# A change to a kernel

A Trainium2 kernel in Tile for eight cores. Each change is traced through the code before it is run; then its result is given, and at the end why.

## The kernel

This version passes the check below. Parts that the changes do not touch are left out, as marked.

~~~python
import numpy as np
from contextlib import ExitStack
from concourse import mybir, bass
from concourse.libnrt import PhysicalAddress, get_dma_mask_from_physical, logical_to_physical_core_id
from concourse.kernels.custom_comms.operand import DstId, remote_transfer
F32 = mybir.dt.float32
BF = mybir.dt.bfloat16
I32 = mybir.dt.int32
I16 = mybir.dt.int16
A = mybir.ActivationFunctionType
ALU = mybir.AluOpType
AX = mybir.AxisListType
PSUM = bass.MemoryType.PSUM
ET = mybir.EngineType
NG = 2
TG = 256
CAP = 64
NS = 8 * CAP
SAFE = 80.0
def input_shard_spec():
    return {"x": (("core_a", "core_b"), None, None, None)}
def bc(ap, axis, n):
    u = ap.unsqueeze(axis)
    shp = list(u.shape)
    shp[axis] = n
    return u.to_broadcast(shp)
def phys_of(arm, logical):
    return logical_to_physical_core_id(logical, arm.node_id_4, trn_type="TRN2")
def send(arm, dst_phys, remote_sem, src, dst, one=False):
    pa = PhysicalAddress.from_phys(dst_phys)
    mask = get_dma_mask_from_physical(arm.pa.phys, dst_phys)
    return remote_transfer(
        dst_ids=[DstId(rid=pa.rid, pnc=pa.pnc)],
        dma_engine_mask=mask & -mask if one else mask,
        remote_sem=remote_sem.sem, src=src, dst=dst)
def n_engines(src_phys, dst_phys):
    return bin(get_dma_mask_from_physical(src_phys, dst_phys)).count("1")
def kernel(tc, ins, outs):
    nc = tc.nc
    ins = {k: v[tuple(slice(None) for _ in v.shape)] for k, v in ins.items()}
    pid = nc.sync.partition_id()
    half = pid % 2
    GROUP = [list(range(8))]
    with ExitStack() as es:
        cp = es.enter_context(tc.tile_pool(name="const", bufs=1))
        wk = es.enter_context(tc.tile_pool(name="work", bufs=2))
        pp = es.enter_context(tc.tile_pool(name="pbuf", bufs=4))
        l0cm = tc.tile_pool(name="l0", bufs=1)
        lp = l0cm.__enter__()
        psS = es.enter_context(tc.tile_pool(name="psS", bufs=2, space=PSUM))
        psA = es.enter_context(tc.tile_pool(name="psA", bufs=2, space=PSUM))
        psG = es.enter_context(tc.tile_pool(name="psG", bufs=2, space=PSUM))
        es.enter_context(tc.manual_schedule(engines={ET.PE, ET.Activation, ET.DVE, ET.SP}))
        def S():
            return psS.tile([128, 2, 512], F32, name="S", tag="S")
        def ACC():
# ... lines 57 to 73 stand in the diff
        nc.sync.dma_start(out=wqkv_sb[:], in_=ins["L1_attn_w_qkv"].rearrange("(t p) c -> p t c", p=128))
        gns = cp.tile([128, 2], BF, name="gns")
        gnb = cp.tile([128, 2], BF, name="gnb")
        nc.sync.dma_start(out=gns[:], in_=ins["L1_attn_gn_scale"].rearrange("(t p) -> p t", p=128))
        nc.sync.dma_start(out=gnb[:], in_=ins["L1_attn_gn_bias"].rearrange("(t p) -> p t", p=128))
        bq_sb = cp.tile([1, 768], BF, name="bq_sb")
        nc.sync.dma_start(out=bq_sb[:], in_=ins["L1_attn_b_qkv"].unsqueeze(0))
        wp_sb = cp.tile([128, 2, 256], BF, name="wp_sb")
        nc.sync.dma_start(out=wp_sb[:], in_=ins["L1_attn_w_proj"].rearrange("(t p) c -> p t c", p=128))
        bp_sb = cp.tile([1, 256], BF, name="bp_sb")
        nc.sync.dma_start(out=bp_sb[:], in_=ins["L1_attn_b_proj"].unsqueeze(0))
        br_sb = cp.tile([1, 8], BF, name="br_sb")
        nc.sync.dma_start(out=br_sb[:], in_=ins["L1_ffn_br"].unsqueeze(0))
        wr_sb = cp.tile([128, 2, 8], BF, name="wr_sb")
        nc.sync.dma_start(out=wr_sb[:], in_=ins["L1_ffn_Wr"].rearrange("(t p) c -> p t c", p=128))
        b1_sb = cp.tile([8, 1024], BF, name="b1_sb")
        nc.sync.dma_start(out=b1_sb[:], in_=ins["L1_ffn_b1"])
        b2_sb = cp.tile([8, 256], BF, name="b2_sb")
        nc.sync.dma_start(out=b2_sb[:], in_=ins["L1_ffn_b2"])
        W1 = [cp.tile([128, 2, 1024], BF, name=f"w1_{e}") for e in range(8)]
        W2 = [cp.tile([128, 8, 256], BF, name=f"w2_{e}") for e in range(8)]
        def load_w1(e):
# ... lines 96 to 102 stand in the diff
        warm = cp.tile([128, 512], BF, name="warm")
        nc.vector.memset(warm[:], 0.0)
        onesb = cp.tile([128, 128], BF, name="onesb")
        nc.vector.memset(onesb[:], 1.0)
        quart = cp.tile([128, 1], BF, name="quart")
        nc.vector.memset(quart[:], 0.125)
        eps5 = cp.tile([128, 1], F32, name="eps5")
        nc.vector.memset(eps5[:], 1e-5)
        identb = cp.tile([128, 128], BF, name="identb")
# ... lines 112 to 119 stand in the diff
        nc.gpsimd.memset(mhalf[:], -0.5)
        jg = cp.tile([128, 16, 8], I32, name="jg")
        nc.gpsimd.iota(jg[:], pattern=[[8, 16], [0, 8]], base=0, channel_multiplier=-1)
        jgf = cp.tile([128, 128], F32, name="jgf")
# ... lines 124 to 132 stand in the diff
        nc.gpsimd.iota(iot[:], pattern=[[1, NS]], base=1, channel_multiplier=0)
        eid = cp.tile([128, 8], F32, name="eid")
        nc.gpsimd.iota(eid[:], pattern=[[1, 8]], base=0, channel_multiplier=0, allow_small_or_imprecise_dtypes=True)
        eoff4 = cp.tile([1, 2, 2, 8], BF, name="eoff4")
        nc.gpsimd.memset(eoff4[:], 0.0)
        nc.gpsimd.iota(eoff4[:, 1], pattern=[[0, 2], [CAP, 8]], base=0, channel_multiplier=0, allow_small_or_imprecise_dtypes=True)
        one4 = cp.tile([1, 2, 2, 8], BF, name="one4")
        nc.gpsimd.memset(one4[:], 0.0)
        nc.gpsimd.memset(one4[:, 1], 1.0)
        Ee = cp.tile([8, 8, CAP], F32, name="Ee")
# ... lines 143 to 158 stand in the diff
                mm(pw[:, i, 0:w], warm[:, 0:128], warm[:, 0:w], start=True, stop=True, skip_group_check=True)
        dummy(5)
        pt = GEN([128, 2, 64], BF)
        for k in range(2):
            nc.tensor.transpose(pt[:, k], wqk_sb[:, k * 128:(k + 1) * 128], identb[0:64, 0:64])
        wqT = cp.tile([128, 2, 4, 32], BF, name="wqT")
        wkT = cp.tile([128, 2, 4, 32], BF, name="wkT")
# ... lines 166 to 194 stand in the diff
                ib = 2 * ip + r
# ... lines 196 to 322 stand in the diff
        with tc.collective(replica_groups=GROUP, shared_outs=[hTp[:], stp[:]], sems=2) as cc:
            for arm in tc.SwitchCoreId([ET.Pool], n=512):
                peer = phys_of(arm, arm.logical ^ 1)
# ... lines 326 to 357 stand in the diff
        mm(gg[:, 0:4], Gm[:], stp[:], start=False, stop=True)
        gmu = cp.tile([128, 2, 2], F32, name="gmu")
        nc.vector.tensor_copy(gmu[:], ggv)
        gb_ = cp.tile([128, 2], F32, name="gb_")
        nc.vector.scalar_tensor_tensor(gb_[:], gmu[:, :, 0], -1.0, gmu[:, :, 0], op0=ALU.mult, op1=ALU.mult)
        gvar = cp.tile([128, 2], F32, name="gvar")
        nc.vector.tensor_tensor(gvar[:], gb_[:], gmu[:, :, 1], op=ALU.add)
        gl_ = cp.tile([128, 2], F32, name="gl_")
# ... lines 366 to 451 stand in the diff
        prowc = cp.tile([128, 2], F32, name="prowc")
        baseT = cp.tile([128, 2, 2, 512], BF, name="baseT")
        lb = cp.tile([128, 4, 8], F32, name="lb")
# ... lines 455 to 471 stand in the diff
                mm(pr[0:1, 0:256], vbc[:, k:k + 1], wp_sb[:, k], start=(k == 0), stop=False, skip_group_check=True)
            mm(pr[0:1, 0:256], onesb[0:1, 0:1], bp_sb[:], start=False, stop=True, skip_group_check=True)
            nc.vector.tensor_copy(prow[:], pr[0:1, 0:256])
            yield
            pc = GEN([128, 16])
            for c in range(2):
                for k in range(2):
                    mm(pc[:, c:c + 1], wp_sb[:, k, c * 128:(c + 1) * 128], vbc[:, k:k + 1], start=(k == 0), stop=False, skip_group_check=True)
                mm(pc[:, c:c + 1], bp_sb[0:1, c * 128:(c + 1) * 128], onesb[0:1, 0:1], start=False, stop=True, skip_group_check=True)
            nc.vector.tensor_copy(prowc[:], pc[:, 0:2])
            pwb = wk.tile([128, 2, 2, 8], BF, name="pwb")
            pwf = wk.tile([128, 2, 8], F32, name="pwf")
# ... lines 484 to 498 left out
            for nb in range(4):
                first = True
                for (i, j) in ((0, 0), (0, 1), (1, 0)):
                    for c in range(2):
                        mm(pl[:, nb], baseT[:, i, c, nb * 128:(nb + 1) * 128], wr2[:, j, c], start=first, stop=False, skip_group_check=True)
                        first = False
# ... lines 505 to 516 left out
            for h in range(2):
                gb2 = GEN([128, 2, 256])
                for i in range(2):
                    mm(gb2[:, i], E[:, (2 * h + i) * 128:(2 * h + i + 1) * 128], b2_sb[:], start=True, stop=True, skip_group_check=True)
                nc.vector.tensor_copy(b2bc[:, 2 * h:2 * h + 2], gb2[:])
                yield
        G = [dict(t=t) for t in range(NG)]
        for t in range(NG):
            G[t]["att"] = cp.tile([128, 2, 256], BF, name=f"att{t}")
            G[t]["attT"] = cp.tile([128, 2, 256], BF, name=f"attT{t}")
            G[t]["t2"] = cp.tile([128, 2, 256], F32, name=f"t2_{t}")
            G[t]["t2T"] = cp.tile([128, 2, 256], F32, name=f"t2T_{t}")
            G[t]["DT"] = cp.tile([128, 4, 256], BF, name=f"DT{t}")
            G[t]["ob"] = cp.tile([128, 2, 256], BF, name=f"ob{t}")
        l0cm.__exit__(None, None, None)
# ... lines 532 to 538 stand in the diff
            rc = wk.tile([128, 2, 4], F32, name="arc")
            nc.vector.reciprocal(rc[:], ov[:, :, :, 32])
            for nb in range(2):
                nc.vector.tensor_tensor(att[:, nb, g * 128:(g + 1) * 128].rearrange("p (h d) -> p h d", h=4), ov[:, nb, :, 0:32], bc(rc[:, nb], 2, 32), op=ALU.mult)
        def att_T(t, k):
            ga = GEN([128, 256], BF)
            for nb in range(2):
                nc.tensor.transpose(ga[:, nb * 128:(nb + 1) * 128], G[t]["att"][:, nb, k * 128:(k + 1) * 128], identb[:])
            nc.vector.tensor_copy(G[t]["attT"][:, k], ga[:])
        def front(t):
            d = G[t]
# ... lines 550 to 563 left out
            rs = wk.tile([128, 2], F32, name="frs")
# ... lines 565 to 622 left out
            xg = wk.tile([128, 2, NS], BF, name="xg")
# ... lines 624 to 630 left out
            else:
                nc.vector.tensor_copy(xg[:, 1], gs[1][:])
            d["xg"] = xg
            d["D"] = D
            yield
        def make_DT(t, eng):
            d = G[t]
            gd = GEN([128, 4, 256], BF)
            for sb in range(4):
                for nb in range(2):
                    nc.tensor.transpose(gd[:, sb, nb * 128:(nb + 1) * 128], d["D"][:, nb, sb * 128:(sb + 1) * 128], identb[:])
            if eng is nc.scalar:
# ... lines 643 to 674 stand in the diff
        def finish_group(t, gz):
            d = G[t]
            for c in range(2):
                nc.vector.tensor_tensor(d["ob"][:, c], gz[:, c], d["t2T"][:, c], op=ALU.add)
        steps = [(t, g, m) for t in range(NG) for g in range(2) for m in range(8)]
# ... lines 680 to 702 stand in the diff
                for _ in range(n):
                    yield
            yield from gen
        def late_norm(t, g, o):
            def gen():
                norm_group(t, g, o)
                yield
                if g == 0:
                    att_T(t, 0)
                    yield
            return gen()
        fill.append(prep())
        for i, (t, g, m) in enumerate(steps):
# ... lines 716 to 720 left out
            P = pp.tile([128, 4, TG], BF, name="P", tag="P")
            nc.scalar.activation(P[:].rearrange("p a b -> p (a b)"), pend[i][:].rearrange("p a b -> p (a b)"), A.Exp, scale=SCALE)
            if i + 2 < len(steps):
                pend.append(scores(i + 2))
            for h in range(4):
                for nb in range(2):
                    mm(ov[:, nb, h], P[:, h, nb * 128:(nb + 1) * 128], v1[:, m, 4 * g + h], start=(m == 0 and h == 0 and nb == 0), stop=(m == 7 and h == 3 and nb == 1), skip_group_check=True)
            if m == 7 and not (t == 1 and g == 1):
                fill.insert(0, late_norm(t, g, ov))
                if t == 0 and g == 1:
# ... lines 731 to 736 stand in the diff
            w2_pair(t, p, gy[:, 0:256], True)
            nc.vector.tensor_tensor(Ys[t][p][:], gy[:, 0:256], b2bc[:, p], op=ALU.add)
        def w1_pair(t, p):
            d = G[t]
# ... lines 741 to 776 stand in the diff
        next(f1)
        more_w2(1)
        next(f1)
        more_w2(1)
        next(f1)
        more_w2(4)
        w1_pair(1, 0)
        gz0 = GEN([128, 2, 256])
# ... lines 785 to 802 left out
        with tc.collective(replica_groups=GROUP, shared_outs=[every[:]], sems=14, stream="out") as cc:
            for t in range(NG):
                ob = G[t]["ob"]
                for arm in tc.SwitchCoreId([ET.Pool, ET.SP], n=512):
                    rank = arm.logical % 8
                    root = phys_of(arm, arm.logical - rank)
                    if rank:
                        cc.remote_dma_fused([send(arm, root, cc.sems[7 * t + rank - 1], ob[:], every[:, rank - 1, t])])
                    else:
                        if t == 0:
                            cc.wait_entry_barrier(synchronizes=[every[:]])
                        nc.sync.dma_start(out=ovw[:, 0, :, t * TG:(t + 1) * TG], in_=ob[:])
                        for r in (1, 2, 4, 5, 6, 3, 7):
                            cc.wait_inc(cc.sems[7 * t + r - 1], n_engines(phys_of(arm, arm.logical + r), root), acquire=[every[:, r - 1, t]])
                            lo = (r % 2) * 512 + t * TG
                            nc.sync.dma_start(out=ovw[:, r // 2, :, lo:lo + TG], in_=every[:, r - 1, t])
~~~

## The check

Each version is built for the chip and then run in the instruction-level simulator with its race detector on. The run must end, and the outputs must be finite and agree with the reference within bounds. A version can fail by a data race, a semaphore race, a deadlock, NaN or inf, wrong values, a read of memory that it has not written, or a refusal by the build. The simulator fills memory that was never written with NaN and refuses most reads of bytes that still belong to an earlier tile. Tile gives a tile its slot at its first write; tiles of one tag take their slots in the order in which the code first writes them, while other ready work may be reordered; a deadlock over slots is found when the kernel is built.

## Change 1, to the kernel above

~~~diff
--- before.py
+++ after.py
@@ -57,17 +57,23 @@
             return psA.tile([128, 512], F32, name="acc", tag="acc")
         def GEN(shape, dt=F32):
             return psG.tile(shape, dt, name="gen", tag="gen")
-        mm = nc.tensor.matmul
+        cols = [0.0]
+        def mm(out, lhsT, rhs, **kw):
+            n = 1
+            for d in rhs.shape[1:]:
+                n *= d
+            cols[0] += n * rhs.shape[0] / 128
+            nc.tensor.matmul(out, lhsT, rhs, **kw)
         nc.scalar.preload_act_table_set("natural_log_exp_and_others")
         wqk_sb = cp.tile([64, 256], BF, name="wqk_sb")
-        nc.scalar.dma_start(out=wqk_sb[0:32], in_=ins["L0_conv_wq"])
-        nc.scalar.dma_start(out=wqk_sb[32:64], in_=ins["L0_conv_wk"])
+        nc.sync.dma_start(out=wqk_sb[0:32], in_=ins["L0_conv_wq"])
+        nc.sync.dma_start(out=wqk_sb[32:64], in_=ins["L0_conv_wk"])
         x_sb = lp.tile([128, 2, 1024], BF, name="x_sb")
         xs = ins["x"][0].rearrange("(t p) h w -> p t (h w)", p=128)
         nc.sync.dma_start(out=x_sb[:, :, 0:512], in_=xs[:, :, bass.ds(half * 512, 512)])
         nc.sync.dma_start(out=x_sb[:, :, 512:1024], in_=xs[:, :, bass.ds(512 - half * 512, 512)])
         wv_sb = cp.tile([128, 2, 256], BF, name="wv_sb")
-        nc.scalar.dma_start(out=wv_sb[:], in_=ins["L0_conv_wv"].rearrange("(t p) c -> p t c", p=128))
+        nc.sync.dma_start(out=wv_sb[:], in_=ins["L0_conv_wv"].rearrange("(t p) c -> p t c", p=128))
         gam = cp.tile([128, 1], BF, name="gam")
         nc.scalar.dma_start(out=gam[:], in_=ins["L0_conv_gamma"].unsqueeze(0).to_broadcast([128, 1]))
         wqkv_sb = lp.tile([128, 2, 768], BF, name="wqkv_sb")
@@ -96,7 +102,8 @@
             nc.sync.dma_start(out=W1[e][:], in_=ins["L1_ffn_W1"][e].rearrange("(t p) h -> p t h", p=128))
         def load_w2(e):
             nc.sync.dma_start(out=W2[e][:], in_=ins["L1_ffn_W2"][e].rearrange("(t p) c -> p t c", p=128))
-        for e in range(7):
+        NEARLY = 5
+        for e in range(NEARLY):
             load_w1(e)
         jmp = cp.tile([128, 128], F32, name="jmp")
         nc.gpsimd.iota(jmp[:], pattern=[[1, 128]], base=0, channel_multiplier=-1, allow_small_or_imprecise_dtypes=True)
@@ -112,8 +119,6 @@
         nc.vector.tensor_scalar(identb[:], jmp[:], 0.0, None, op0=ALU.is_equal)
         identf = cp.tile([128, 128], F32, name="identf")
         nc.vector.tensor_scalar(identf[:], jmp[:], 0.0, None, op0=ALU.is_equal)
-        nonef = cp.tile([2, 128], F32, name="nonef")
-        nc.vector.memset(nonef[:], -1.0)
         v0 = lp.tile([128, 8, 257], BF, name="v0")
         nc.gpsimd.memset(v0[:, :, 256:257], 1.0)
         mhalf = cp.tile([128, 2], F32, name="mhalf")
@@ -124,9 +129,13 @@
         nc.gpsimd.tensor_copy(jgf[:], jg[:].rearrange("p a b -> p (a b)"))
         U = cp.tile([128, 128], BF, name="U")
         nc.gpsimd.tensor_scalar(U[:], jmp[:], 0.0, None, op0=ALU.is_gt)
-        wr3 = lp.tile([128, 2, 3, 256], BF, name="wr3")
-        for k in range(2):
-            nc.gpsimd.tensor_copy(wr3[:, k].rearrange("p t (h d) -> p t h d", h=8), wqkv_sb[:, k].rearrange("p (h t d) -> p t h d", h=8, t=3))
+        v1 = cp.tile([128, 8, 8, 33], BF, name="v1")
+        nc.gpsimd.memset(v1[:, :, :, 32:33], 1.0)
+        gnsf = cp.tile([128, 2], F32, name="gnsf")
+        nc.gpsimd.tensor_copy(gnsf[:], gns[:])
+        wru = lp.tile([128, 2, 3, 256], BF, name="wru")
+        for k in range(2):
+            nc.gpsimd.tensor_copy(wru[:, k].rearrange("p t (h d) -> p t h d", h=8), wqkv_sb[:, k].rearrange("p (h t d) -> p t h d", h=8, t=3))
         bq3 = cp.tile([1, 3, 256], BF, name="bq3")
         nc.gpsimd.tensor_copy(bq3[:].rearrange("p t (h d) -> p t h d", h=8), bq_sb[:].rearrange("p (h t d) -> p t h d", h=8, t=3))
         iot = cp.tile([128, NS], I16, name="iot")
@@ -143,16 +152,6 @@
         nc.gpsimd.iota(Ee[:], pattern=[[1, 8], [0, CAP]], base=0, channel_multiplier=-1, allow_small_or_imprecise_dtypes=True)
         E = cp.tile([8, NS], BF, name="E")
         nc.gpsimd.tensor_scalar(E[:], Ee[:].rearrange("p a b -> p (a b)"), 0.0, None, op0=ALU.is_equal)
-        v1 = cp.tile([128, 8, 8, 33], BF, name="v1")
-        nc.gpsimd.memset(v1[:, :, :, 32:33], 1.0)
-        hp_ = cp.tile([128, 4], F32, name="hp_")
-        nc.gpsimd.iota(hp_[:], pattern=[[32, 4]], base=0, channel_multiplier=-1, allow_small_or_imprecise_dtypes=True)
-        hlo = cp.tile([128, 4], F32, name="hlo")
-        nc.gpsimd.tensor_scalar(hlo[:], hp_[:], 0.0, None, op0=ALU.is_le)
-        hhi = cp.tile([128, 4], F32, name="hhi")
-        nc.gpsimd.tensor_scalar(hhi[:], hp_[:], -32.0, None, op0=ALU.is_gt)
-        hmask = cp.tile([128, 4], F32, name="hmask")
-        nc.gpsimd.tensor_tensor(hmask[:], hlo[:], hhi[:], op=ALU.mult)
         pw = S()
         def dummy(n, i=0, w=512):
             for _ in range(n):
@@ -166,29 +165,29 @@
         nc.vector.tensor_copy(wkT[:], bc(pt[:, :, 32:64], 2, 4))
         nc.vector.tensor_copy(wqT[:], bc(pt[:, :, 0:32], 2, 4))
         dummy(2)
+        qT0 = lp.tile([128, 1024], BF, name="qT0")
+        kT0 = lp.tile([128, 512], BF, name="kT0")
+        gk0 = ACC()
+        for k in range(2):
+            mm(gk0[:], wkT[:, k].rearrange("p a b -> p (a b)"), x_sb[:, k, 0:512], start=(k == 0), stop=(k == 1))
+        gq0 = ACC()
+        for k in range(2):
+            mm(gq0[:], wqT[:, k].rearrange("p a b -> p (a b)"), x_sb[:, k, 0:512], start=(k == 0), stop=(k == 1))
+        nc.scalar.copy(kT0[:], gk0[:])
+        for h in range(2):
+            nc.vector.tensor_copy(qT0[:, h * 256:(h + 1) * 256], gq0[:, h * 256:(h + 1) * 256])
         pt2 = GEN([128, 2, 256], BF)
         for k in range(2):
             for o in range(2):
                 nc.tensor.transpose(pt2[:, k, o * 128:(o + 1) * 128], wv_sb[:, o, k * 128:(k + 1) * 128], identb[:])
         wvT = cp.tile([128, 2, 256], BF, name="wvT")
         nc.scalar.copy(wvT[:], pt2[:])
-        dummy(1)
-        qT0 = lp.tile([128, 1024], BF, name="qT0")
-        kT0 = lp.tile([128, 512], BF, name="kT0")
-        gk0 = GEN([128, 512])
-        sa = S()
-        for k in range(2):
-            mm(gk0[:], wkT[:, k].rearrange("p a b -> p (a b)"), x_sb[:, k, 0:512], start=(k == 0), stop=(k == 1))
-        for k in range(2):
-            mm(sa[:, 1], wqT[:, k].rearrange("p a b -> p (a b)"), x_sb[:, k, 0:512], start=(k == 0), stop=(k == 1))
+        gq1 = GEN([128, 512])
+        for k in range(2):
+            mm(gq1[:], wqT[:, k].rearrange("p a b -> p (a b)"), x_sb[:, k, 512:1024], start=(k == 0), stop=(k == 1))
         gamf = cp.tile([128, 1], F32, name="gamf")
         nc.vector.tensor_copy(gamf[:], gam[:])
-        nc.vector.tensor_copy(kT0[:], gk0[:])
-        nc.scalar.copy(qT0[:, 0:512], sa[:, 1])
-        gq0 = ACC()
-        for k in range(2):
-            mm(gq0[:], wqT[:, k].rearrange("p a b -> p (a b)"), x_sb[:, k, 512:1024], start=(k == 0), stop=(k == 1))
-        nc.scalar.copy(qT0[:, 512:1024], gq0[:])
+        nc.vector.tensor_copy(qT0[:, 512:1024], gq1[:])
         def l0_scores(ip):
             s = S()
             for r in range(2):
@@ -196,127 +195,155 @@
                 rg = 32 * (ib % 4)
                 mm(s[:, r], qT0[rg:rg + 32, ib * 128:(ib + 1) * 128], kT0[rg:rg + 32, :], start=True, stop=True)
             return s
-        def l0_v(ip, eng):
+        def l0_v(ip):
             g = GEN([128, 2, 256])
             for r in range(2):
                 ib = 2 * ip + r
                 for k in range(2):
                     mm(g[:, r], x_sb[:, k, ib * 128:(ib + 1) * 128], wvT[:, k], start=(k == 0), stop=(k == 1))
-            if eng is nc.scalar:
-                nc.scalar.activation(v0[:, 2 * ip:2 * ip + 2, 0:256], g[:], A.Copy, scale=gamf[:])
-            else:
-                nc.vector.tensor_scalar(v0[:, 2 * ip:2 * ip + 2, 0:256], g[:], gamf[:], None, op0=ALU.mult)
-        sqq = lp.tile([128, 1024], BF, name="sqq")
-        sqk = lp.tile([128, 512], BF, name="sqk")
-        nc.vector.tensor_tensor(sqk[:], kT0[:], kT0[:], op=ALU.mult)
-        for ch in range(2):
-            nc.vector.tensor_tensor(sqq[:, ch * 512:(ch + 1) * 512], qT0[:, ch * 512:(ch + 1) * 512], qT0[:, ch * 512:(ch + 1) * 512], op=ALU.mult)
-        l0_v(0, nc.scalar)
-        l0_v(1, nc.scalar)
-        pn = ACC()
-        for b in range(4):
-            mm(pn[:, b:b + 1], sqk[:, b * 128:(b + 1) * 128], quart[:], start=True, stop=True, skip_group_check=True)
-        for b in range(8):
-            mm(pn[:, 4 + b:5 + b], sqq[:, b * 128:(b + 1) * 128], quart[:], start=True, stop=True, skip_group_check=True)
-        nmx = wk.tile([128, 2], F32, name="nmx")
-        nc.vector.tensor_reduce(nmx[:, 0:1], pn[:, 0:4], axis=AX.X, op=ALU.max)
-        nc.vector.tensor_reduce(nmx[:, 1:2], pn[:, 4:12], axis=AX.X, op=ALU.max)
-        Ss = [l0_scores(0)]
-        pn2 = ACC()
-        nc.tensor.transpose(pn2[0:2, 0:128], nmx[:], identf[:])
-        nm1 = wk.tile([2, 1], F32, name="nm1")
-        nc.vector.tensor_reduce(nm1[:], pn2[0:2, 0:128], axis=AX.X, op=ALU.max)
-        pn3 = ACC()
-        mm(pn3[:, 0:1], nonef[:], nm1[:], start=True, stop=True)
-        Ss.append(l0_scores(1))
-        shift0 = cp.tile([128, 1], F32, name="shift0")
-        nc.vector.tensor_scalar(shift0[:], pn3[:, 0:1], SAFE, 0.0, op0=ALU.add, op1=ALU.min)
-        l0_v(2, nc.vector)
-        l0_v(3, nc.vector)
+            nc.vector.tensor_scalar(v0[:, 2 * ip:2 * ip + 2, 0:256], g[:], gamf[:], None, op0=ALU.mult)
+        P0 = [pp.tile([128, 2, 512], BF, name="P", tag="P") for _ in range(4)]
+        os_ = [ACC(), ACC()]
+        def l0_exp(ip, s):
+            nc.scalar.activation(P0[ip][:], s[:], A.Exp)
+        def l0_pv(jb, ip):
+            for r in range(2):
+                ib = 2 * ip + r
+                mm(os_[jb][:, 0:257], P0[ip][:, r, jb * 128:(jb + 1) * 128], v0[:, ib], start=(ib == 0), stop=(ib == 7))
+        s0 = l0_scores(0)
+        l0_exp(0, s0)
+        l0_v(0)
+        s1 = l0_scores(1)
+        l0_exp(1, s1)
+        l0_v(1)
+        s2 = l0_scores(2)
+        l0_exp(2, s2)
+        l0_pv(0, 0)
+        l0_pv(1, 0)
+        l0_v(2)
+        s3 = l0_scores(3)
+        l0_exp(3, s3)
+        l0_pv(0, 1)
+        l0_pv(1, 1)
+        l0_v(3)
+        l0_pv(0, 2)
+        l0_pv(1, 2)
         xT = lp.tile([128, 4, 256], BF, name="xT")
         g = GEN([128, 4, 256], BF)
         for r in range(4):
             for k in range(2):
                 nc.tensor.transpose(g[:, r, k * 128:(k + 1) * 128], x_sb[:, k, r * 128:(r + 1) * 128], identb[:])
         nc.vector.tensor_copy(xT[:], g[:])
+        wr3 = cp.tile([128, 2, 3, 256], BF, name="wr3")
+        for k in range(2):
+            nc.vector.tensor_scalar(wr3[:, k], wru[:, k], gnsf[:, k:k + 1], None, op0=ALU.mult)
+        l0_pv(0, 3)
+        l0_pv(1, 3)
+        os_ += [GEN([128, 512]), GEN([128, 512])]
+        for jb in (2, 3):
+            for ip in range(4):
+                l0_pv(jb, ip)
         g1 = cp.tile([128, 128], F32, name="g1")
         nc.vector.tensor_scalar(g1[:], jgf[:], 0.0, 1.0 / 8192, op0=ALU.is_le, op1=ALU.mult)
         Gm = cp.tile([128, 128], F32, name="Gm")
         nc.vector.scalar_tensor_tensor(Gm[:], jgf[:], -8.0, g1[:], op0=ALU.is_gt, op1=ALU.mult)
-        gnsf = cp.tile([128, 2], F32, name="gnsf")
-        nc.vector.tensor_copy(gnsf[:], gns[:])
-        os_ = [ACC(), ACC(), GEN([128, 512]), GEN([128, 512])]
-        for ip in range(4):
-            P = pp.tile([128, 2, 512], BF, name="P", tag="P")
-            nc.scalar.activation(P[:], Ss[ip][:], A.Exp, bias=shift0[:])
-            if ip + 2 < 4:
-                Ss.append(l0_scores(ip + 2))
-            for jb in range(4):
-                for r in range(2):
-                    ib = 2 * ip + r
-                    mm(os_[jb][:, 0:257], P[:, r, jb * 128:(jb + 1) * 128], v0[:, ib], start=(ib == 0), stop=(ib == 7))
         t0 = lp.tile([128, 4, 256], F32, name="t0")
         t1b = lp.tile([128, 4, 256], BF, name="t1b")
         sqt = lp.tile([128, 4, 256], BF, name="sqt")
         base = cp.tile([128, 4, 256], F32, name="base")
-        sm = lp.tile([128, 4], F32, name="sm")
-        ss = lp.tile([128, 4], F32, name="ss")
-        den = lp.tile([128, 4], F32, name="den")
-        deni = lp.tile([128, 4], F32, name="deni")
         junk = lp.tile([128, 256], BF, name="junk")
+        sm, ss, den, deni, mean, msq, var, rl, rs, nm2, r1 = ([lp.tile([128, 2], F32, name=f"{n}{i}") for i in range(2)] for n in (
+            "sm", "ss", "den", "deni", "mean", "msq", "var", "rl", "rs", "nm2", "r1"))
+        def den_of(jb):
+            i, c = jb // 2, slice(jb % 2, jb % 2 + 1)
+            nc.vector.tensor_scalar(den[i][:, c], os_[jb][:, 256:257], 1e-30, None, op0=ALU.max)
+        def rec_of(jb):
+            i, c = jb // 2, slice(jb % 2, jb % 2 + 1)
+            nc.vector.reciprocal(deni[i][:, c], den[i][:, c])
+        def t0_of(jb):
+            i, c = jb // 2, slice(jb % 2, jb % 2 + 1)
+            nc.vector.scalar_tensor_tensor(t0[:, jb], os_[jb][:, 0:256], deni[i][:, c], xT[:, jb], op0=ALU.mult, op1=ALU.add, accum_out=sm[i][:, c])
+        def sq_of(jb):
+            i, c = jb // 2, slice(jb % 2, jb % 2 + 1)
+            nc.scalar.activation(junk[:], t0[:, jb], A.Square, accum_out=ss[i][:, c])
+        def mean_of(i):
+            nc.vector.tensor_scalar(mean[i][:], sm[i][:], 1.0 / 256, None, op0=ALU.mult)
+        def msq_of(i):
+            nc.vector.tensor_tensor(msq[i][:], mean[i][:], mean[i][:], op=ALU.mult)
+        def var_of(i):
+            nc.vector.scalar_tensor_tensor(var[i][:], ss[i][:], 1.0 / 256, msq[i][:], op0=ALU.mult, op1=ALU.subtract)
+        def rs_of(i):
+            nc.scalar.activation(rl[i][:], var[i][:], A.Ln, bias=eps5[:])
+            nc.scalar.activation(rs[i][:], rl[i][:], A.Exp, scale=-0.5)
+        def t1_of(jb):
+            i, c = jb // 2, slice(jb % 2, jb % 2 + 1)
+            nc.vector.tensor_scalar(t1b[:, jb], t0[:, jb], mean[i][:, c], rs[i][:, c], op0=ALU.subtract, op1=ALU.mult)
+        def sqt_of(jb):
+            nc.vector.tensor_tensor(sqt[:, jb], t1b[:, jb], t1b[:, jb], op=ALU.mult)
         pw = S()
-        def den_of(jb):
-            nc.vector.tensor_scalar(den[:, jb:jb + 1], os_[jb][:, 256:257], 1e-30, None, op0=ALU.max)
+        cst = S()
+        pm = cst[:, 0, 0:16]
+        pb = cst[:, 0, 16:22]
+        pwr = cst[:, 0, 32:48].rearrange("p (k e) -> p k e", k=2)
+        for k in range(2):
+            mm(pm[:, 0:8], onesb[:], wr_sb[:, k], start=(k == 0), stop=(k == 1), skip_group_check=True)
+        mm(pm[:, 8:16], onesb[0:1, :], br_sb[:], start=True, stop=True, skip_group_check=True)
+        dummy(2)
+        for g in range(2):
+            for t in range(3):
+                c = 3 * g + t
+                for k in range(2):
+                    mm(pb[:, c:c + 1], wru[:, k, t, g * 128:(g + 1) * 128], gnb[:, k:k + 1], start=(k == 0), stop=False, skip_group_check=True)
+                mm(pb[:, c:c + 1], bq3[0:1, t, g * 128:(g + 1) * 128], onesb[0:1, 0:1], start=False, stop=True, skip_group_check=True)
+        dummy(5)
         den_of(0)
         den_of(1)
-        nc.vector.reciprocal(deni[:, 0:1], den[:, 0:1])
-        for jb in range(4):
-            if jb + 2 < 4:
-                den_of(jb + 2)
-            if jb + 1 < 4:
-                nc.vector.reciprocal(deni[:, jb + 1:jb + 2], den[:, jb + 1:jb + 2])
-            nc.vector.scalar_tensor_tensor(t0[:, jb], os_[jb][:, 0:256], deni[:, jb:jb + 1], xT[:, jb], op0=ALU.mult, op1=ALU.add, accum_out=sm[:, jb:jb + 1])
-            nc.scalar.activation(junk[:], t0[:, jb], A.Square, accum_out=ss[:, jb:jb + 1])
-        mean = lp.tile([128, 4], F32, name="mean")
-        nc.vector.tensor_scalar(mean[:], sm[:], 1.0 / 256, None, op0=ALU.mult)
-        msq = lp.tile([128, 4], F32, name="msq")
-        nc.vector.tensor_tensor(msq[:], mean[:], mean[:], op=ALU.mult)
-        var = lp.tile([128, 4], F32, name="var")
-        nc.vector.scalar_tensor_tensor(var[:], ss[:], 1.0 / 256, msq[:], op0=ALU.mult, op1=ALU.subtract)
-        dummy(13)
-        rl = lp.tile([128, 4], F32, name="rl")
-        nc.scalar.activation(rl[:], var[:], A.Ln, bias=eps5[:])
-        rs = lp.tile([128, 4], F32, name="rs")
-        nc.scalar.activation(rs[:], rl[:], A.Exp, scale=-0.5)
-        nm2 = lp.tile([128, 4], F32, name="nm2")
-        nc.vector.scalar_tensor_tensor(nm2[:], mean[:], -1.0, rs[:], op0=ALU.mult, op1=ALU.mult)
-        nc.gpsimd.tensor_scalar(t1b[:, 3], t0[:, 3], mean[:, 3:4], rs[:, 3:4], op0=ALU.subtract, op1=ALU.mult)
-        nc.scalar.activation(t1b[:, 2], t0[:, 2], A.Identity, scale=rs[:, 2:3], bias=nm2[:, 2:3])
-        for i in range(2):
-            nc.vector.tensor_scalar(t1b[:, i], t0[:, i], mean[:, i:i + 1], rs[:, i:i + 1], op0=ALU.subtract, op1=ALU.mult)
-        for i in range(2):
-            nc.vector.tensor_tensor(sqt[:, i], t1b[:, i], t1b[:, i], op=ALU.mult)
+        rec_of(0)
+        rec_of(1)
+        t0_of(0)
+        sq_of(0)
+        t0_of(1)
+        sq_of(1)
+        den_of(2)
+        mean_of(0)
+        rec_of(2)
+        msq_of(0)
+        t0_of(2)
+        var_of(0)
+        sq_of(2)
+        rs_of(0)
+        den_of(3)
+        rec_of(3)
+        t0_of(3)
+        sq_of(3)
+        t1_of(0)
+        mean_of(1)
+        t1_of(1)
+        msq_of(1)
+        sqt_of(0)
+        var_of(1)
+        rs_of(1)
+        sqt_of(1)
+        t1_of(2)
+        t1_of(3)
         nc.scalar.activation(sqt[:, 2], t1b[:, 2], A.Square)
-        nc.vector.tensor_tensor(sqt[:, 3], t1b[:, 3], t1b[:, 3], op=ALU.mult)
-        r1 = lp.tile([128, 4], F32, name="r1")
-        nc.vector.tensor_scalar(r1[:], rs[:], 1.0, None, op0=ALU.add)
+        sqt_of(3)
         hTo = cp.tile([128, 1024], BF, name="hTo")
         hTp = cp.tile([128, 1024], BF, name="hTp")
         sto = cp.tile([128, 4], F32, name="sto")
         stp = cp.tile([128, 4], F32, name="stp")
         pst = ACC()
         gT_ = [GEN([128, 512], BF), GEN([128, 512], BF)]
-        order = (0, 1, 2, 3)
-        for jb in order:
+        def stat_mm(i, src, jb, first):
+            for k in range(2):
+                c = 2 * k + i
+                mm(pst[:, c:c + 1], src[:, jb, k * 128:(k + 1) * 128], onesb[:, 0:1], start=(first and k == 0), stop=(jb == 3), skip_group_check=True)
+        for jb in range(4):
             for k in range(2):
                 nc.tensor.transpose(gT_[k][:, jb * 128:(jb + 1) * 128], t1b[:, jb, k * 128:(k + 1) * 128], identb[:])
-        first = True
-        for (i, src) in ((0, t1b), (1, sqt)):
-            for jb in order:
-                for k in range(2):
-                    c = 2 * k + i
-                    mm(pst[:, c:c + 1], src[:, jb, k * 128:(k + 1) * 128], onesb[:, 0:1], start=first, stop=(jb == 3), skip_group_check=True)
-                    first = False
+            stat_mm(0, t1b, jb, jb == 0)
+        for jb in range(4):
+            stat_mm(1, sqt, jb, False)
         nc.vector.tensor_copy(sto[:], pst[:, 0:4])
         nc.scalar.copy(hTo[:, 0:512], gT_[0][:])
         nc.vector.tensor_copy(hTo[:, 512:1024], gT_[1][:])
@@ -326,32 +353,35 @@
                 cc.remote_dma_fused([send(arm, peer, cc.sems[0], sto[:], stp[:], one=True)])
                 cc.remote_dma_fused([send(arm, peer, cc.sems[1], hTo[:], hTp[:])])
             cc.wait_inc(cc.sems[0], 1, acquire=[stp[:]])
-            got = cc.wait_inc(cc.sems[1], 16, acquire=[hTp[:]])
+            cc.wait_inc(cc.sems[1], 16, acquire=[hTp[:]])
         gate = cp.tile([128, 4], F32, name="gate")
         nc.sync.dma_start(out=gate[:], in_=stp[:])
-        wrf = cp.tile([128, 2, 8], F32, name="wrf")
-        nc.vector.tensor_copy(wrf[:], wr_sb[:])
-        pm = GEN([128, 32])
-        for k in range(2):
-            mm(pm[:, 0:8], onesb[:], wr_sb[:, k], start=(k == 0), stop=(k == 1), skip_group_check=True)
-        mm(pm[:, 8:16], onesb[0:1, :], br_sb[:], start=True, stop=True, skip_group_check=True)
         dummy(2)
+        gw = GEN([128, 2, 256], BF)
+        for k in range(2):
+            for c in range(2):
+                nc.tensor.transpose(gw[:, c, k * 128:(k + 1) * 128], wp_sb[:, k, c * 128:(c + 1) * 128], identb[:])
+        dummy(4)
+        bqk = cp.tile([128, 6], F32, name="bqk")
+        nc.vector.tensor_copy(bqk[:], pb)
         cm = cp.tile([128, 8], F32, name="cm")
         nc.vector.tensor_scalar(cm[:], pm[:, 0:8], 1.0 / 256, None, op0=ALU.mult)
         brb = cp.tile([128, 8], F32, name="brb")
         nc.vector.tensor_copy(brb[:], pm[:, 8:16])
+        wpT = lp.tile([128, 2, 256], BF, name="wpT")
+        nc.scalar.copy(wpT[:], gw[:])
+        wrf = cp.tile([128, 2, 8], F32, name="wrf")
+        nc.vector.tensor_copy(wrf[:], wr_sb[:])
         wrc = cp.tile([128, 2, 8], F32, name="wrc")
         nc.vector.tensor_tensor(wrc[:], wrf[:], bc(cm[:], 1, 2), op=ALU.subtract)
+        vbc = cp.tile([128, 2], BF, name="vbc")
+        nc.vector.tensor_copy(vbc[:], bqk[:].rearrange("p (g t) -> p g t", t=3)[:, :, 2])
         wr2 = cp.tile([128, 2, 2, 8], BF, name="wr2")
         nc.vector.tensor_copy(wr2[:, 0], wrc[:])
-        gw = GEN([128, 2, 256], BF)
-        for k in range(2):
-            for c in range(2):
-                nc.tensor.transpose(gw[:, c, k * 128:(k + 1) * 128], wp_sb[:, k, c * 128:(c + 1) * 128], identb[:])
-        wpT = lp.tile([128, 2, 256], BF, name="wpT")
-        nc.scalar.copy(wpT[:], gw[:])
         nc.vector.tensor_tensor(wr2[:, 1], wrc[:], wr2[:, 0], op=ALU.subtract)
-        dummy(4)
+        for i in range(2):
+            nc.vector.tensor_scalar(r1[i][:], rs[i][:], 1.0, None, op0=ALU.add)
+            nc.vector.scalar_tensor_tensor(nm2[i][:], mean[i][:], -1.0, rs[i][:], op0=ALU.mult, op1=ALU.mult)
         gg = ACC()
         ggv = gg[:, 0:4].rearrange("p (k i) -> p k i", k=2)
         mm(gg[:, 0:4], Gm[:], sto[:], start=True, stop=False)
@@ -366,86 +396,59 @@
         nc.scalar.activation(gl_[:], gvar[:], A.Ln, bias=eps5[:])
         grs = cp.tile([128, 2], F32, name="grs")
         nc.scalar.activation(grs[:], gl_[:], A.Exp, scale=-0.5)
-        wpr = cp.tile([128, 2, 2, 8], BF, name="wpr")
-        pwt = GEN([128, 32])
-        pwr = pwt[:, 0:16].rearrange("p (k e) -> p k e", k=2)
         for k in range(2):
             for c in range(2):
                 for i in range(2):
                     mm(pwr[:, k], wpT[:, c, k * 128:(k + 1) * 128], wr2[:, i, c], start=(c == 0 and i == 0), stop=(c == 1 and i == 1), skip_group_check=True)
         dummy(6)
-        W3 = cp.tile([128, 2, 3, 256], BF, name="W3")
-        for k in range(2):
-            nc.vector.tensor_scalar(W3[:, k, 0:2, 0:128], wr3[:, k, 0:2, 0:128], gnsf[:, k:k + 1], grs[:, k:k + 1], op0=ALU.mult, op1=ALU.mult)
-        Aa = cp.tile([128, 2], F32, name="Aa")
-        nc.vector.tensor_tensor(Aa[:], gnsf[:], grs[:], op=ALU.mult)
-        mA = cp.tile([128, 2], F32, name="mA")
-        nc.vector.tensor_tensor(mA[:], gmu[:, :, 0], Aa[:], op=ALU.mult)
-        nc.vector.tensor_scalar(W3[:, 0, 2], wr3[:, 0, 2], gnsf[:, 0:1], grs[:, 0:1], op0=ALU.mult, op1=ALU.mult)
-        Bb = cp.tile([128, 2], BF, name="Bb")
-        nc.vector.tensor_tensor(Bb[:], gnb[:], mA[:], op=ALU.subtract)
-        nc.vector.tensor_scalar(W3[:, 1, 2], wr3[:, 1, 2], gnsf[:, 1:2], grs[:, 1:2], op0=ALU.mult, op1=ALU.mult)
+        hn = [cp.tile([128, 2, 512], BF, name=f"hn{i}") for i in range(2)]
+        wpr = cp.tile([128, 2, 2, 8], BF, name="wpr")
+        for (i, src) in ((0, hTo), (1, hTp)):
+            for k in range(2):
+                nc.vector.tensor_scalar(hn[i][:, k], src[:, k * 512:(k + 1) * 512], gmu[:, k, 0:1], grs[:, k:k + 1], op0=ALU.subtract, op1=ALU.mult)
+            if i == 0:
+                nc.vector.tensor_copy(wpr[:, 0], pwr)
+        nc.vector.tensor_tensor(wpr[:, 1], pwr, wpr[:, 0], op=ALU.subtract)
         base2 = cp.tile([128, 2, 4, 256], BF, name="base2")
         for jb in range(4):
-            nc.gpsimd.tensor_scalar(base[:, jb], t0[:, jb], r1[:, jb:jb + 1], nm2[:, jb:jb + 1], op0=ALU.mult, op1=ALU.add)
+            i, c = jb // 2, slice(jb % 2, jb % 2 + 1)
+            nc.gpsimd.tensor_scalar(base[:, jb], t0[:, jb], r1[i][:, c], nm2[i][:, c], op0=ALU.mult, op1=ALU.add)
         for jb in range(4):
             nc.gpsimd.tensor_copy(base2[:, 0, jb], base[:, jb])
             nc.gpsimd.tensor_tensor(base2[:, 1, jb], base[:, jb], base2[:, 0, jb], op=ALU.subtract)
-        qm = [cp.tile([128, 4, 512], BF, name=f"qm{g}") for g in range(2)]
+        qT = [cp.tile([128, 512], BF, name=f"qT{g}") for g in range(2)]
         kT = [cp.tile([128, 1024], BF, name=f"kT{g}") for g in range(2)]
-        bqk = cp.tile([128, 6], F32, name="bqk")
-        vbc = cp.tile([128, 2], BF, name="vbc")
-        hTs = (hTo, hTp)
-        def hview(ch, k, lo, n):
-            return hTs[ch][:, k * 512 + lo:k * 512 + lo + n]
-        def biases(g, ts, tile=None):
-            pb = tile if tile is not None else GEN([128, 3])
-            for t in ts:
-                for k in range(2):
-                    mm(pb[:, t:t + 1], wr3[:, k, t, g * 128:(g + 1) * 128], Bb[:, k:k + 1], start=(k == 0), stop=False, skip_group_check=True)
-                mm(pb[:, t:t + 1], bq3[0:1, t, g * 128:(g + 1) * 128], onesb[0:1, 0:1], start=False, stop=True, skip_group_check=True)
-            nc.vector.tensor_copy(bqk[:, 3 * g + ts[0]:3 * g + ts[-1] + 1], pb[:, ts[0]:ts[-1] + 1])
-            if 2 in ts:
-                nc.vector.tensor_copy(vbc[:, g:g + 1], pb[:, 2:3])
-        qt_ = [cp.tile([128, 512], BF, name=f"qt{g}") for g in range(2)]
-        def mask_q(g, gq, lo, n):
-            nc.vector.tensor_scalar(qt_[g][:, lo:lo + n], gq[:, lo:lo + n], bqk[:, 3 * g:3 * g + 1], None, op0=ALU.add)
-            for h in range(4):
-                nc.vector.tensor_scalar(qm[g][:, h, lo:lo + n], qt_[g][:, lo:lo + n], hmask[:, h:h + 1], None, op0=ALU.mult)
-        def make_k(g, ch, eng):
+        def make_q(g, lo, n, tile):
+            for k in range(2):
+                mm(tile[:, 0:n], wr3[:, k, 0, g * 128:(g + 1) * 128], hn[0][:, k, lo:lo + n], start=(k == 0), stop=(k == 1))
+            nc.vector.tensor_scalar(qT[g][:, lo:lo + n], tile[:, 0:n], bqk[:, 3 * g:3 * g + 1], None, op0=ALU.add)
+        def k_mm(g, ch, tile):
+            for k in range(2):
+                mm(tile[:], wr3[:, k, 1, g * 128:(g + 1) * 128], hn[ch][:, k], start=(k == 0), stop=(k == 1))
+        def make_k(g, ch):
             gk = GEN([128, 512])
-            for k in range(2):
-                mm(gk[:], W3[:, k, 1, g * 128:(g + 1) * 128], hview(ch, k, 0, 512), start=(k == 0), stop=(k == 1))
-            dst = kT[g][:, ch * 512:(ch + 1) * 512]
-            nc.vector.tensor_scalar(dst, gk[:], bqk[:, 3 * g + 1:3 * g + 2], None, op0=ALU.add)
+            k_mm(g, ch, gk)
+            nc.vector.tensor_scalar(kT[g][:, ch * 512:(ch + 1) * 512], gk[:], bqk[:, 3 * g + 1:3 * g + 2], None, op0=ALU.add)
         def make_v(ip):
             g = GEN([128, 2, 256])
             for r in range(2):
                 b = 2 * ip + r
                 for k in range(2):
-                    mm(g[:, r], hview(b // 4, k, (b % 4) * 128, 128), W3[:, k, 2], start=(k == 0), stop=(k == 1))
+                    mm(g[:, r], hn[b // 4][:, k, (b % 4) * 128:(b % 4 + 1) * 128], wr3[:, k, 2], start=(k == 0), stop=(k == 1))
             nc.vector.tensor_copy(v1[:, 2 * ip:2 * ip + 2, :, 0:32], g[:].rearrange("p a (h d) -> p a h d", h=8))
-        gk_ = [GEN([128, 512]), ACC()]
+        gk_ = GEN([128, 512])
         gq_ = ACC()
-        for k in range(2):
-            mm(gq_[:], W3[:, k, 0, 0:128], hview(0, k, 0, 512), start=(k == 0), stop=(k == 1))
-        for k in range(2):
-            mm(gk_[0][:], W3[:, k, 1, 0:128], hview(0, k, 0, 512), start=(k == 0), stop=(k == 1))
-        biases(0, (0, 1), pwt[:, 16:19])
-        for k in range(2):
-            mm(gk_[1][:], W3[:, k, 1, 0:128], hview(1, k, 0, 512), start=(k == 0), stop=(k == 1))
+        make_q(0, 0, TG, gq_)
+        k_mm(0, 0, gk_)
+        for (lo, hi) in ((0, 128), (128, 512)):
+            nc.scalar.activation(kT[0][:, lo:hi], gk_[:, lo:hi], A.Identity, bias=bqk[:, 1:2])
+        gk2 = GEN([128, 512])
+        k_mm(0, 1, gk2)
+        nc.vector.tensor_scalar(kT[0][:, 512:1024], gk2[:], bqk[:, 1:2], None, op0=ALU.add)
         dummy(3)
-        mask_q(0, gq_, 0, TG)
-        for ch in range(2):
-            nc.scalar.activation(kT[0][:, ch * 512:(ch + 1) * 512], gk_[ch][:], A.Identity, bias=bqk[:, 1:2])
-        mask_q(0, gq_, TG, TG)
-        for k in range(2):
-            nc.vector.tensor_scalar(W3[:, k, 0:2, 128:256], wr3[:, k, 0:2, 128:256], gnsf[:, k:k + 1], grs[:, k:k + 1], op0=ALU.mult, op1=ALU.mult)
-        nc.vector.tensor_copy(wpr[:, 0], pwr)
-        nc.vector.tensor_tensor(wpr[:, 1], pwr, wpr[:, 0], op=ALU.subtract)
         for e in range(8):
-            if e == 7:
-                load_w1(7)
+            if e >= NEARLY:
+                load_w1(e)
             load_w2(e)
         SCALE = float(1.0 / np.sqrt(32.0))
         prow = cp.tile([1, 256], BF, name="prow")
@@ -455,17 +458,15 @@
         b1T = cp.tile([128, 8, 8], BF, name="b1T")
         b2bc = cp.tile([128, 4, 256], BF, name="b2bc")
         def prep():
-            gq = GEN([128, 512])
-            for k in range(2):
-                mm(gq[:], W3[:, k, 0, 128:256], hview(0, k, 0, 512), start=(k == 0), stop=(k == 1))
-            biases(1, (0, 1, 2))
-            mask_q(1, gq, 0, 512)
-            yield
-            make_k(1, 0, nc.vector)
-            yield
-            make_k(1, 1, nc.vector)
-            yield
-            biases(0, (2,))
+            make_q(1, 0, 512, GEN([128, 512]))
+            yield
+            make_k(1, 0)
+            yield
+            yield
+            make_k(1, 1)
+            yield
+            yield
+            make_q(0, TG, TG, GEN([128, 512]))
             yield
             pr = GEN([128, 512])
             for k in range(2):
@@ -532,7 +533,7 @@
         lp2 = es.enter_context(tc.tile_pool(name="late", bufs=1, reuse_waits="tile"))
         for t in range(NG):
             G[t]["hpre"] = lp2.tile([128, 8, 8, CAP], BF, name=f"hpre{t}")
-        gTs = lp2.tile([128, 8, 8, CAP], BF, name="gTs")
+        gT = [lp2.tile([128, 8, 8, CAP], BF, name=f"gelu{t}") for t in range(NG)]
         every = lp2.tile([128, 7, 2, 2, 256], BF, name="every")
         def norm_group(t, g, ov):
             att = G[t]["att"]
@@ -643,32 +644,26 @@
                 nc.scalar.copy(d["DT"][:], gd[:])
             else:
                 nc.vector.tensor_copy(d["DT"][:], gd[:])
-        def w1_mm(t, e, g, bias):
-            d = G[t]
+        def w1_mm(t, e, g):
             for hb in range(8):
-                if bias:
-                    mm(g[:, hb], b1_sb[:, hb * 128:(hb + 1) * 128], E[:, e * CAP:(e + 1) * CAP], start=True, stop=False, skip_group_check=True)
                 for k in range(2):
-                    mm(g[:, hb], W1[e][:, k, hb * 128:(hb + 1) * 128], d["xg"][:, k, e * CAP:(e + 1) * CAP], start=(k == 0 and not bias), stop=(k == 1), skip_group_check=True)
+                    mm(g[:, hb], W1[e][:, k, hb * 128:(hb + 1) * 128], G[t]["xg"][:, k, e * CAP:(e + 1) * CAP], start=(k == 0), stop=(k == 1), skip_group_check=True)
+        def w1_one(t, e):
+            g = GEN([128, 8, CAP])
+            w1_mm(t, e, g)
+            nc.vector.tensor_tensor(G[t]["hpre"][:, e], g[:], bc(b1T[:, :, e], 2, CAP), op=ALU.add)
         def w1_all(t):
             for e in range(8):
-                g = GEN([128, 8, CAP])
-                w1_mm(t, e, g, False)
-                nc.vector.tensor_tensor(G[t]["hpre"][:, e], g[:], bc(b1T[:, :, e], 2, CAP), op=ALU.add)
+                w1_one(t, e)
                 w1_done.append(e)
                 yield
-        def w1_gelu(t, e):
-            s = S()
-            g = s[:, 0].rearrange("p (a b) -> p a b", a=8)
-            w1_mm(t, e, g, True)
-            nc.scalar.activation(gTs[:, e], g, A.Gelu)
         def gelu_pair(t, p):
-            nc.scalar.activation(gTs[:, 2 * p:2 * p + 2], G[t]["hpre"][:, 2 * p:2 * p + 2], A.Gelu)
+            nc.scalar.activation(gT[t][:, 2 * p:2 * p + 2], G[t]["hpre"][:, 2 * p:2 * p + 2], A.Gelu)
         def w2_pair(t, p, gy, first):
             for hb in range(8):
                 for r in range(2):
                     e = 2 * p + r
-                    mm(gy[64 * r:64 * r + 64, :], gTs[:, e, hb], W2[e][:, hb], start=(hb == 0 and first), stop=(hb == 7), skip_group_check=True)
+                    mm(gy[64 * r:64 * r + 64, :], gT[t][:, e, hb], W2[e][:, hb], start=(hb == 0 and first), stop=(hb == 7), skip_group_check=True)
         def y_pair(t, p, Y, gz):
             for c in range(2):
                 mm(gz[:, c], Y[:, c * 128:(c + 1) * 128], G[t]["DT"][:, p], start=(p == 0 and c == 0), stop=(p == 3), skip_group_check=True)
@@ -680,23 +675,26 @@
         def scores(i):
             t, g, m = steps[i]
             s = S()
-            for r in range(2):
-                mm(s[:, r].rearrange("p (h n) -> p h n", h=2), kT[g][:, m * 128:(m + 1) * 128], qm[g][:, 2 * r:2 * r + 2, t * TG:(t + 1) * TG], start=True, stop=True, skip_group_check=True)
+            for h in (0, 2, 1, 3):
+                mm(s[:, h // 2, (h % 2) * TG:(h % 2 + 1) * TG], kT[g][32 * h:32 * h + 32, m * 128:(m + 1) * 128], qT[g][32 * h:32 * h + 32, t * TG:(t + 1) * TG], start=True, stop=True, skip_group_check=True)
             return s
         pend = [scores(0), scores(1)]
         fill = []
         w1_done = []
         ov = None
         def run_fill(n=1):
-            cols = 0
             for _ in range(n):
                 while fill:
                     try:
-                        cols += next(fill[0]) or 0
+                        next(fill[0])
                         break
                     except StopIteration:
                         fill.pop(0)
-            return cols
+        def keep_warm(n):
+            w = min(512, int(n - cols[0]))
+            if w >= 64:
+                mm(GEN([128, 512])[:, 0:w], warm[:, 0:128], warm[:, 0:w], start=True, stop=True, skip_group_check=True)
+            cols[0] = 0.0
         def spaced(gen, gaps):
             for n in gaps:
                 next(gen, None)
@@ -731,6 +729,7 @@
                     fill += [spaced(front(0), (1, 1, 3, 1, 2)), w1_all(0)]
             if i >= 1:
                 run_fill(1 if i % 8 != 1 or i < 8 else 2)
+            keep_warm(900)
         Ys = [[lp2.tile([128, 256], BF, name=f"Y{t}{p}") for p in range(4)] for t in range(NG)]
         def w2_Y(t, p):
             gy = ACC()
@@ -741,36 +740,35 @@
             s = S()
             sv = s[:].rearrange("p r (a b) -> p r a b", a=8)
             for r in range(2):
-                w1_mm(t, 2 * p + r, sv[:, r], False)
+                w1_mm(t, 2 * p + r, sv[:, r])
             nc.vector.tensor_tensor(d["hpre"][:, 2 * p:2 * p + 2], sv, bc(b1T[:, :, 2 * p:2 * p + 2].rearrange("p h e -> p e h"), 3, CAP), op=ALU.add)
             gelu_pair(t, p)
         norm_group(1, 1, ov)
         left = [e for e in range(8) if e not in w1_done]
-        full = [p for p in range(4) if 2 * p not in left and 2 * p + 1 not in left]
-        for p in full:
-            gelu_pair(0, p)
-        half = [e for e in w1_done if e // 2 not in full]
-        for e in half:
-            nc.scalar.activation(gTs[:, e], G[0]["hpre"][:, e], A.Gelu)
-        w2q = list(full)
+        w2q = []
+        for p in range(4):
+            if 2 * p + 1 in w1_done:
+                gelu_pair(0, p)
+                w2q.append(p)
         def more_w1(n):
             for _ in range(n):
                 if left:
                     e = left.pop(0)
-                    w1_gelu(0, e)
+                    w1_one(0, e)
                     if e % 2:
+                        gelu_pair(0, e // 2)
                         w2q.append(e // 2)
         def more_w2(n):
             for _ in range(n):
                 if w2q:
                     w2_Y(0, w2q.pop(0))
         f1 = front(1)
-        more_w1(2)
+        more_w1(1)
         next(f1)
         more_w1(1)
         next(f1)
         make_DT(0, nc.scalar)
-        more_w1(2)
+        more_w1(1)
         next(f1)
         more_w1(8)
         more_w2(1)
~~~

### Trace

1. The diff, hunk by hunk.
 - `mm` becomes a wrapper that counts columns. Three loads move to the sync queue, and `NEARLY = 5` delays W1[5..7].
 - `nonef`, `hmask` and `wr3` in `lp` go. `v1`, `gnsf` and `wru` are made early on Pool.
 - Layer 0: `gk0` and `gq0` take `acc`, `gq1` takes `gen`. The softmax shift is gone. Four `P0` tiles and `os_` accumulate in a new order.
 - Statistics are split into pairs. `cst = S()` holds pm, pb and pwr in one bank.
 - After the exchange, `hn`, a scaled `wr3` and `qT` replace `W3` and `qm`.
 - `scores` makes four 32-row matmuls. `keep_warm` adds at most one `gen` tile per step. The tail uses `w1_one` and two `gT` tiles.

2. Wrapper. Every printed call passes out, lhsT, rhs as access patterns, with the flags by keyword. For `warm[:, 0:512]`, n is 512 and 512 is added; for `onesb[0:1, 0:1]`, 1/128 is added. These are Python numbers at build time, so only `keep_warm` depends on them.

3. Loads. `load_w1(e)` for e = 5, 6, 7 now follows the `gate` DMA on SP. That DMA waits for `stp`, which the peer's Pool sends; nothing before the send reads W1[5..7]. No cycle arises here.

4. `S` slots at the start. The first `pw` takes one and is never read; s0 takes the other, and s1 follows `pw`'s last dummy. s2 needs `l0_exp(0)` and s3 needs `l0_exp(1)`, both earlier in Activation order with their inputs already issued. `cst` is first written by the pm matmul before the new `pw` is written by `dummy(2)`; they follow s2 and s3. `cst` ends at the `wpr[:, 1]` subtract and `pw` at `dummy(3)`, both before `scores(0)` and `scores(1)` on their engines.

5. `acc` and `gen` slots. gk0 and gq0 end at the kT0 and qT0 copies, before `l0_pv(0, 0)`. On `gen`: pt, pt2, gq1, four `l0_v` tiles, the xT tile, then os_[2] and os_[3]. The last two wait for the `v0` write of pair 3 and the `xT` copy, whose DVE predecessors need no later PE work. `pst` waits for `t0_of(0)`, and the two `gT_` tiles for `t0_of(2)` and `t0_of(3)`. Every reader is issued ahead of the waiter.

6. Do the shared banks lose partial sums? In `cst[:, 0]` each group runs to its stop before the next start, so clearing bits leaves finished data alone. In `pst` the only start is jb = 0, k = 0, column 0. The Trainium skill's PSUM page says it clears the bits of the whole bank, so columns 2, 1 and 3 first overwrite and then add. Sums stay right.

7. Without `shift0`, can `A.Exp` overflow? Scores above about 88 would be needed. The generator and the weights' scale are not printed; nothing printed proves such a score, so a small risk stays. When the old bound was under 80 the shift was 0 and the result is the same.

8. Algebra. Old: W = wr·gns·grs with bias wr·(gnb − mu·gns·grs) + bq. New: `hn` = (h − mu)·grs, `wr3` = wru·gns, bias wru·gnb + bq. These agree. Column 3g + t of `pb` matches `bqk[:, 3 * g:...]`, and `vbc` takes t = 2. `hn[1]` reads `hTp` after `acquire=[hTp[:]]`.

9. Lifetimes. After `l0cm.__exit__` the printed fill code reads `wr3`, `hn`, `qT`, `kT`, all in `cp`; `wru`, `t0`, `r1` and `nm2` are read before. `cp` loses `qm` (8 KiB), `W3` (3) and `qt_` (2), and gains `hn` (4), `qT` (2) and `wr3` (3). `late` gains 8 KiB. Growth is small.

10. Is `qT`/`kT` written before `scores`? `prep` runs from i = 1: qT[1] at 1, kT[1] first half at 2, nothing at 3, second half at 4, nothing at 5, qT[0] upper half at 6. `scores(8)` is issued at i = 6 and `scores(16)` at i = 14. Closed by that count.

11. `scores` itself. h runs 0, 2, 1, 3. Operands are `kT[g][32 * h:32 * h + 32, ...]` and the same rows of `qT`, so the row tiles are 0, 64, 32, 96. Outputs: h = 0 goes to bank 0, columns 0..255; h = 2 to bank 1, 0..255; h = 1 to bank 0, 256..511; h = 3 to bank 1, 256..511. All cover 128 partitions.
 Can h = 0 and h = 1 be in flight together? The Trainium skill's TensorE page says matmuls on distinct row groups run concurrently, starting about 4 ns apart. With 256 columns (over 100 ns), h = 1 starts some 8 ns after h = 0, with only h = 2 between. The alternating order puts one short start gap between them, not an end. Both write bank 0 in all four quadrants. The PSUM page says different row tiles may not access one bank at the same time, and that such writes raise the collision error from 4 columns up. Nothing semaphore-like lies between these two PE instructions; queue order is all they get, and that does not separate row tiles. h = 2 and h = 3 repeat this in bank 1.

12. Does the passing code hold the same pattern? `l0_scores` also uses row tiles, but `s[:, r]` gives each its own bank, and the next tile is another slot. The old `scores` used all 128 rows with a masked q, so no two row tiles met. The overlap is new here, in each of the 32 steps.

13. `keep_warm`. At i = 0 the count is far over 900, so w is negative and nothing is issued. A later step with 500 gives w = 400. It takes a `gen` slot between fill steps. Whether `front` holds two `gen` tiles across a yield lies in left-out lines and cannot be settled; the same holds for `w1_one` between the `next(f1)` calls.

14. Tail. `left` runs upward; an odd e triggers `gelu_pair` after both halves of `hpre` are written, and `w2q` follows. `gT[0]` and `gT[1]` no longer share bytes. Correct.

15. Weighing. Layer 0, the statistics, the algebra and the lifetimes close. The fault met first is step 11: two row tiles write one PSUM bank at once, from `scores(0)` onward, on every schedule. Slot trouble in unseen lines and an exp overflow are only possible. The forecast is a PSUM bank conflict; the doubt is whether the detector follows row tiles of one engine.

Verdict before the run: it fails with a data race (chance of passing: 45 in 100).

### Result

The version failed with a data race.

~~~text
concourse.bass_interp.WorkerRaceCondition: Worker process crashed during simulation: 1 (exit code 1), 2 (exit code 1), 4 (exit code 1), 5 (exit code 1), 6 (exit code 1), 8 (exit code 1)
Worker 1 raised bass_rust.PsumBankConflict: PSUM bank conflict (core 0): PE WRITE(S_1651) and the earlier PE WRITE(S_1651) both use PSUM bank 2, partitions 0-31, and nothing orders them: the earlier instruction is PE instruction #340 and engine PE is only synchronized with PE instructions through #328. PSUM collision: two Tensor Engine matmuls from different row tiles (stationary operands at SBUF partitions 0 and 32, tiling mode 32x128) write the same PSUM bank quadrant (partitions 0-127 and 0-127) without ordering. The PE array runs different row tiles of one tiling mode concurrently; on trn2 [cut]
Prior Instruction I-1652 :  PE Matmult wait:S[DVE_88]>=70 out=[dt.float32@S_1651_set:[[1024, 128], [1, 256]]] in=[dt.bfloat16@qT0_1593_set:[[512, 32], [1, 256]], dt.bfloat16@kT0_1595_set:[[1024, 32], [1, 128]]] start_tensor_calc=True stop_tensor_calc=True tile_size=(32, 128) tile_position=(0, 0) ldweights=False  layer=timed_kernel
Current Instruction I-1654 :  PE Matmult out=[dt.float32@S_1651_set+256:[[1024, 128], [1, 256]]] in=[dt.bfloat16@qT0_1593_set+16384:[[512, 32], [1, 256]], dt.bfloat16@kT0_1595_set+32768:[[1024, 32], [1, 128]]] start_tensor_calc=True stop_tensor_calc=True tile_size=(32, 128) tile_position=(32, 0) ldweights=False  layer=timed_kernel
Prior Instruction Traceback:
File "kernel.py", line 681, in kernel
pend = [scores(0), scores(1)]
File "kernel.py", line 679, in scores
mm(s[:, h // 2, (h % 2) * TG:(h % 2 + 1) * TG], kT[g][32 * h:32 * h + 32, m * 128:(m + 1) * 128], qT[g][32 * h:32 * h + 32, t * TG:(t + 1) * TG], start=True, stop=True, skip_group_check=True)
File "kernel.py", line 66,
~~~

## Trying a fix

Step 11 holds: I-1652 is h = 0 (position 0) and I-1654 is h = 1 (position 32; offsets 16384 and 32768 are 32 rows of 512 and 1024). Both write S_1651, bank 2; PE #340 lies past the synchronized #328. Each bank needs one row tile.

~~~diff
--- before.py
+++ after.py
@@ -676,6 +676,9 @@
             t, g, m = steps[i]
             s = S()
-            for h in (0, 2, 1, 3):
-                mm(s[:, h // 2, (h % 2) * TG:(h % 2 + 1) * TG], kT[g][32 * h:32 * h + 32, m * 128:(m + 1) * 128], qT[g][32 * h:32 * h + 32, t * TG:(t + 1) * TG], start=True, stop=True, skip_group_check=True)
+            for j in range(2):
+                b = 2 * (m // 2) + j
+                for r in range(2):
+                    h = 2 * (m % 2) + r
+                    mm(s[:, r, j * TG:(j + 1) * TG], kT[g][32 * h:32 * h + 32, b * 128:(b + 1) * 128], qT[g][32 * h:32 * h + 32, t * TG:(t + 1) * TG], start=True, stop=True, skip_group_check=True)
             return s
         pend = [scores(0), scores(1)]
@@ -721,7 +724,9 @@
             if i + 2 < len(steps):
                 pend.append(scores(i + 2))
-            for h in range(4):
+            for a in range(4):
+                h = 2 * (m % 2) + a // 2
+                b = 2 * (m // 2) + a % 2
                 for nb in range(2):
-                    mm(ov[:, nb, h], P[:, h, nb * 128:(nb + 1) * 128], v1[:, m, 4 * g + h], start=(m == 0 and h == 0 and nb == 0), stop=(m == 7 and h == 3 and nb == 1), skip_group_check=True)
+                    mm(ov[:, nb, h], P[:, a, nb * 128:(nb + 1) * 128], v1[:, b, 4 * g + h], start=(m == 0 and a == 0 and nb == 0), stop=(m == 7 and a == 3 and nb == 1), skip_group_check=True)
             if m == 7 and not (t == 1 and g == 1):
                 fill.insert(0, late_norm(t, g, ov))
~~~

Each step now takes two heads over two key blocks, so each bank sees one row tile; a reused slot waits for its exp. Eight steps still cover 4 heads times 8 blocks once, and one start clears the `ov` bank. Step m needs only v1 pair m // 2, likely ready in the left-out lines. No space is added. The main risk is a fault hidden so far: the `gen` tiles of `keep_warm`, or the tail. Chance of passing: 77 in 100.

The patched version passed the check.

The pass confirms that one row tile per bank removes the conflict, and that the head and block indices still agree with the reference; it was not run on a chip. The patch cures the fault and keeps the 32-row matmuls without a mask. It gives up four row tiles within one step: each step uses two. That the `v1` pair is ready was a guess at left-out lines, and the pass bears it out. No other printed place needed mending.

## Why change 1 failed

The deciding rule is on the Trainium skill's PSUM page and in the message: different row tiles may not access one bank at once, and software must order them. TensorE queue order does not.

Before the change, `scores` used all 128 rows with the masked `qm`, so its matmuls formed no two row tiles.

The fault is not only the simulator's. The page reports error 1004 measured on the chip for such writes at 4 or more columns, and these have 256. This kernel itself was not run on one.

The trace in hindsight. The forecast was right. Step 11 decided it and holds, and so does step 12, which found that the older version used all 128 rows and that `l0_scores` gives each `r` its own bank.

Step 1 is wrong in one detail: `NEARLY = 5` delays only W1[5] and W1[6], because the older code already loaded W1[7] late, with `if e == 7`. Nothing in the forecast rests on it.

Steps 7 and 13 rested on unprinted inputs and left-out lines. The patched version touches neither the missing shift nor `keep_warm`, and it passed. So, for this check, the scores do not overflow on the drawn inputs and the extra `gen` tiles cause no deadlock. Other inputs are not covered, and what a chip does is not run. The doubt in step 15, whether the detector follows row tiles of one engine, is settled: it does.

To carry over. When matmuls use slices of the array's rows, of 32 or of 64 rows, list for each slice its row tile and its output bank; two row tiles of one tiling mode sharing a bank and quadrant need an order other than the TensorE queue.
